# Index preparation split by consumer, and second-half index spreads, copies and one-hot builds rescheduled into the layer loop

A Trainium2 kernel in raw Bass, reviewed for correctness before it was run.

## The reference

~~~python
import numpy as np
import jax
import jax.numpy as jnp
def _softmax(x, axis=-1):
    return jax.nn.softmax(x, axis=axis)
def _gelu(x):
    return jax.nn.gelu(x, approximate=True)
def _silu(x):
    return jax.nn.silu(x)
def _sigmoid(x):
    return jax.nn.sigmoid(x)
def _layernorm(x, axis=-1, eps=1e-05):
    m = jnp.mean(x, axis=axis, keepdims=True)
    v = jnp.var(x, axis=axis, keepdims=True)
    return (x - m) / jnp.sqrt(v + eps)
def _scatter_add(tgt, idx, src, axis=0):
    return tgt.at[idx].add(src)
def _segment_sum(src, seg, n):
    return jax.ops.segment_sum(src, seg, n)
kernel_name = 'mk_rec_standalone_d1_rec_r8_69416d'
def setup_inputs(seed: int=0):
    np.random.seed(seed)
    _w = jnp.asarray
    def _rec_inputs():
        import jax
        import jax.numpy as jnp
        _rk = jax.random.key(seed)
        r_dense = -0.00338568 + 1.0005 * jax.random.normal(jax.random.fold_in(_rk, 1), (2048, 13), jnp.float32)
        r_s0 = jax.random.randint(jax.random.fold_in(_rk, 2), (2048,), 13, 999973, jnp.int32)
        r_s1 = jax.random.randint(jax.random.fold_in(_rk, 3), (2048,), 17, 199980, jnp.int32)
        r_s2 = jax.random.randint(jax.random.fold_in(_rk, 4), (2048,), 9, 99996, jnp.int32)
        r_s3 = jax.random.randint(jax.random.fold_in(_rk, 5), (2048,), 0, 375, jnp.int32)
        r_s4 = jax.random.randint(jax.random.fold_in(_rk, 6), (2048,), 0, 375, jnp.int32)
        r_s5 = jax.random.randint(jax.random.fold_in(_rk, 7), (2048,), 0, 1000, jnp.int32)
        r_s6 = jax.random.randint(jax.random.fold_in(_rk, 8), (2048,), 0, 500, jnp.int32)
        r_s7 = jax.random.randint(jax.random.fold_in(_rk, 9), (2048,), 0, 100, jnp.int32)
        return (r_dense, r_s0, r_s1, r_s2, r_s3, r_s4, r_s5, r_s6, r_s7)
    r_dense, r_s0, r_s1, r_s2, r_s3, r_s4, r_s5, r_s6, r_s7 = _rec_inputs()
    def _L0_rec_setup():
        import jax, jax.numpy as jnp
        import numpy as np
        B = 2048
        D = 64
        ND = 13
        VOCABS = [125000, 25000, 12500, 375, 375, 1000, 500, 100]
        H_IN = (len(VOCABS) + 1) * D
        key = jax.random.key(seed)
        ks = jax.random.split(key, 40)
        inp = {'dense': jax.random.normal(ks[0], (B, ND), jnp.float32)}
        for i, v in enumerate(VOCABS):
            inp[f's{i}'] = jax.random.randint(ks[1 + i], (B,), 0, v)
            inp[f'E{i}'] = jax.random.normal(ks[9 + i], (v, D), jnp.float32) * 0.01
            inp[f'w{i}'] = jax.random.normal(ks[17 + i], (v, 1), jnp.float32) * 0.01
        inp['wc0'] = jax.random.normal(ks[25], (VOCABS[3] * VOCABS[4], 1), jnp.float32) * 0.01
        inp['wc1'] = jax.random.normal(ks[26], (VOCABS[5] * VOCABS[6], 1), jnp.float32) * 0.01
        inp['Wd_deep'] = jax.random.normal(ks[27], (ND, D), jnp.float32) * 0.05
        inp['Wd_wide'] = jax.random.normal(ks[28], (ND, 1), jnp.float32) * 0.05
        inp['W1'] = jax.random.normal(ks[29], (H_IN, 512), jnp.float32) * 0.02
        inp['W2'] = jax.random.normal(ks[30], (512, 256), jnp.float32) * 0.02
        inp['W3'] = jax.random.normal(ks[31], (256, 1), jnp.float32) * 0.02
        inp['bias'] = jnp.zeros((1, 1), jnp.float32)
        return inp
    _L0_rec_all = _L0_rec_setup()
    _L0_rec_in = {k: v for k, v in _L0_rec_all.items() if k in ('E0', 'E1', 'E2', 'E3', 'E4', 'E5', 'E6', 'E7', 'w0', 'w1', 'w2', 'w3', 'w4', 'w5', 'w6', 'w7', 'wc0', 'wc1', 'Wd_deep', 'Wd_wide', 'W1', 'W2', 'W3', 'bias')}
    del _L0_rec_all
    return {'r_dense': r_dense, 'r_s0': r_s0, 'r_s1': r_s1, 'r_s2': r_s2, 'r_s3': r_s3, 'r_s4': r_s4, 'r_s5': r_s5, 'r_s6': r_s6, 'r_s7': r_s7, 'L0_rec_E0': _L0_rec_in['E0'], 'L0_rec_E1': _L0_rec_in['E1'], 'L0_rec_E2': _L0_rec_in['E2'], 'L0_rec_E3': _L0_rec_in['E3'], 'L0_rec_E4': _L0_rec_in['E4'], 'L0_rec_E5': _L0_rec_in['E5'], 'L0_rec_E6': _L0_rec_in['E6'], 'L0_rec_E7': _L0_rec_in['E7'], 'L0_rec_w0': _L0_rec_in['w0'], 'L0_rec_w1': _L0_rec_in['w1'], 'L0_rec_w2': _L0_rec_in['w2'], 'L0_rec_w3': _L0_rec_in['w3'], 'L0_rec_w4': _L0_rec_in['w4'], 'L0_rec_w5': _L0_rec_in['w5'], 'L0_rec_w6': _L0_rec_in['w6'], 'L0_rec_w7': _L0_rec_in['w7'], 'L0_rec_wc0': _L0_rec_in['wc0'], 'L0_rec_wc1': _L0_rec_in['wc1'], 'L0_rec_Wd_deep': _L0_rec_in['Wd_deep'], 'L0_rec_Wd_wide': _L0_rec_in['Wd_wide'], 'L0_rec_W1': _L0_rec_in['W1'], 'L0_rec_W2': _L0_rec_in['W2'], 'L0_rec_W3': _L0_rec_in['W3'], 'L0_rec_bias': _L0_rec_in['bias']}
def reference(r_dense, r_s0, r_s1, r_s2, r_s3, r_s4, r_s5, r_s6, r_s7, L0_rec_E0, L0_rec_E1, L0_rec_E2, L0_rec_E3, L0_rec_E4, L0_rec_E5, L0_rec_E6, L0_rec_E7, L0_rec_w0, L0_rec_w1, L0_rec_w2, L0_rec_w3, L0_rec_w4, L0_rec_w5, L0_rec_w6, L0_rec_w7, L0_rec_wc0, L0_rec_wc1, L0_rec_Wd_deep, L0_rec_Wd_wide, L0_rec_W1, L0_rec_W2, L0_rec_W3, L0_rec_bias):
    import jax
    import jax.numpy as jnp
    def _L0_rec_ref(dense, s0, s1, s2, s3, s4, s5, s6, s7, E0, E1, E2, E3, E4, E5, E6, E7, w0, w1, w2, w3, w4, w5, w6, w7, wc0, wc1, Wd_deep, Wd_wide, W1, W2, W3, bias):
        import jax, jax.numpy as jnp
        import numpy as np
        B = 2048
        D = 64
        ND = 13
        VOCABS = [125000, 25000, 12500, 375, 375, 1000, 500, 100]
        H_IN = (len(VOCABS) + 1) * D
        S = [s0, s1, s2, s3, s4, s5, s6, s7]
        E = [E0, E1, E2, E3, E4, E5, E6, E7]
        w = [w0, w1, w2, w3, w4, w5, w6, w7]
        wide = dense @ Wd_wide
        for si, wi in zip(S, w):
            wide = wide + wi[si]
        wide = wide + wc0[S[3] * VOCABS[4] + S[4]]
        wide = wide + wc1[S[5] * VOCABS[6] + S[6]]
        deep_in = jnp.concatenate([dense @ Wd_deep] + [Ei[si] for Ei, si in zip(E, S)], axis=1)
        h = jax.nn.relu(deep_in @ W1)
        h = jax.nn.relu(h @ W2)
        deep = h @ W3
        return bias + deep + wide
    y = _L0_rec_ref(r_dense, r_s0, r_s1, r_s2, r_s3, r_s4, r_s5, r_s6, r_s7, L0_rec_E0, L0_rec_E1, L0_rec_E2, L0_rec_E3, L0_rec_E4, L0_rec_E5, L0_rec_E6, L0_rec_E7, L0_rec_w0, L0_rec_w1, L0_rec_w2, L0_rec_w3, L0_rec_w4, L0_rec_w5, L0_rec_w6, L0_rec_w7, L0_rec_wc0, L0_rec_wc1, L0_rec_Wd_deep, L0_rec_Wd_wide, L0_rec_W1, L0_rec_W2, L0_rec_W3, L0_rec_bias)
    return y
_drawn_inputs = setup_inputs
def setup_inputs(seed=0):
    import zlib
    import numpy as np
    out = dict(_drawn_inputs(seed))
    spreads = {}
    factors = {'L0_rec_E0': 8.0,
     'L0_rec_E1': 8.0,
     'L0_rec_E2': 8.0,
     'L0_rec_E3': 8.0,
     'L0_rec_E4': 8.0,
     'L0_rec_E5': 8.0,
     'L0_rec_E6': 8.0,
     'L0_rec_E7': 8.0,
     'L0_rec_Wd_deep': 7.114,
     'L0_rec_W1': 5.509,
     'L0_rec_W2': 5.635,
     'L0_rec_W3': 5.254,
     'L0_rec_w0': 22.994,
     'L0_rec_w1': 7.08,
     'L0_rec_w2': 8.0,
     'L0_rec_w3': 8.0,
     'L0_rec_w4': 8.0,
     'L0_rec_w5': 8.0,
     'L0_rec_w6': 8.0,
     'L0_rec_w7': 8.0,
     'L0_rec_wc0': 8.0,
     'L0_rec_wc1': 8.0}
    for name, (base, spread) in spreads.items():
        noise = np.random.default_rng([zlib.crc32(name.encode()), seed]).standard_normal(out[name].shape)
        drawn = base * np.exp(spread * noise) if base else spread * noise
        out[name] = jnp.asarray(drawn.astype(out[name].dtype))
    for name, factor in factors.items():
        out[name] = (out[name] * factor).astype(out[name].dtype)
    return out
~~~

## The kernel before

This version passed the check below.

~~~python
import numpy as np
import concourse.bass as bass
from concourse import mybir
from contextlib import ExitStack
P = 128
BATCH = 2048
D = 64
ND = 13
VOCABS = [125000, 25000, 12500, 375, 375, 1000, 500, 100]
H1, H2 = 512, 256
GATHERED = [0, 1, 2, 5]
LOOKED_UP = [3, 4, 6, 7]
FIELDS = GATHERED + LOOKED_UP
NG, NL, NF = len(GATHERED), len(LOOKED_UP), len(FIELDS)
ROW = D + 1
CROSSES = [(3, 4), (5, 6)]
NX = len(CROSSES)
SPLIT = 3
TILES = BATCH // P
BLOCK = 512
BT = BLOCK // P
BLOCKS = BATCH // BLOCK
PAIR = 2 * BLOCK
PT = 2 * BT
CHUNKS = [-(-VOCABS[f] // P) for f in LOOKED_UP]
CHUNK0 = [sum(CHUNKS[:i]) for i in range(NL)]
NCH = sum(CHUNKS)
GROUPS = [[0, 1], [2, 3]]
NGR = len(GROUPS)
UNITS = NGR * PT
BUILT = [c + n for c, n in zip(CHUNK0, CHUNKS)]
LOOK_BANKS = 3
SPREADS = NL * 2
KB = NF * D // P
TURN_ORDER = [2, 0, 3, 1]
M1, M2 = H1 // P, H2 // P
TURNS = M1 + M2
NROWS = SPLIT * SPLIT * ND
DFOLD = 8
WDENSE_AFTER, FIRST_TURN_AFTER = [10, 12], 12
MERGED = 10
WARM_UP = 8
ONEHOT_SLOTS = [range(0, 3), range(3, 6), range(6, 8), range(8, 11)]
LOOK_SLOTS = [range(0, 0)] * 2 + [range(0, 2), range(2, 4), range(4, 7), range(7, 10), range(10, 12), range(12, 14),
                                  range(14, 16)]
def slot(slots, n):
    return slots[n] if n < len(slots) else range(0)
WDENSE_AFTER, FIRST_TURN_AFTER = [10, 12], 12
MERGED = 10
WARM_UP = 8
SPREAD_SLOTS = [range(0, 3), range(3, 6), range(6, 8)]
ONEHOT_SLOTS = [range(0, 0), range(0, 3), range(3, 6), range(6, 8), range(8, 11)]
LOOK_SLOTS = [range(0, 0)] * 3 + [range(0, 3), range(3, 6), range(6, 9), range(9, 12), range(12, 14),
                                  range(14, 16)]
def slot(slots, n):
    return slots[n] if n < len(slots) else range(0)
def program(nc, index, dense_t, big, small, wc, wd_deep_t, wd_wide, w1, w2, w3, bias, out):
    f32, bf16, f16, i32 = mybir.dt.float32, mybir.dt.bfloat16, mybir.dt.float16, mybir.dt.int32
    f32r = mybir.dt.float32r
    ALU, ACT, AX = mybir.AluOpType, mybir.ActivationFunctionType, mybir.AxisListType
    dense_dram = nc.dram_tensor("dense_dram", (SPLIT, ND, BATCH), bf16, kind="Internal").ap()
    with ExitStack() as ctx:
        def sb(name, shape, dt):
            return ctx.enter_context(nc.sbuf_tensor(name, shape, dt))
        def pb(name, shape):
            return ctx.enter_context(nc.psum_tensor(name, shape, f32))
        def sem(name):
            return ctx.enter_context(nc.semaphore(name))
        idx_raw = sb("idx_raw", [P, NF, TILES], i32)
        idx_f = sb("idx_f", [P, NF + NX, TILES], f32)
        idx_wrap = sb("idx_wrap", [P, NF + NX, TILES], f32)
        idx_sum = sb("idx_sum", [P, NF + NX, TILES], f32)
        vocab = sb("vocab", [P, NF + NX, TILES], f32)
        vocab_last = sb("vocab_last", [P, NF + NX, TILES], f32)
        idx_gather = sb("idx_gather", [P, NG, TILES], i32)
        idx_cross = sb("idx_cross", [P, NX, TILES], i32)
        idx_look = sb("idx_look", [P, NL, TILES], f16)
        idx_bc = sb("idx_bc", [P, NL, PAIR], f16)
        zero = sb("zero", [P, P], f32)
        zero16 = sb("zero16", [P, BLOCK], bf16)
        ident = sb("ident", [P, P], f32)
        ident16 = sb("ident16", [P, P], f16)
        row_id = sb("row_id", [P, max(CHUNKS)], f32)
        table = sb("table", [P, NCH, ROW], f32)
        table_parts = sb("table_parts", [P, NCH, SPLIT, ROW], bf16)
        onehot = sb("onehot", [P, NCH, PAIR], bf16)
        dense_sb = sb("dense_sb", [ND * DFOLD, BATCH // DFOLD], f32)
        dense_parts = sb("dense_parts", [ND * DFOLD, SPLIT, BATCH // DFOLD], bf16)
        dense_stack = sb("dense_stack", [NROWS, BATCH], bf16)
        wd_sb = sb("wd_sb", [D, ND], f32)
        wd_rep = sb("wd_rep", [D, SPLIT * SPLIT, ND], f32)
        take_rest = sb("take_rest", [NROWS, SPLIT - 1], f32)
        w1d_sb = sb("w1d_sb", [D, H1], f32)
        wdense = sb("wdense", [NROWS, H1 + 1], f32)
        wdense_parts = sb("wdense_parts", [NROWS, SPLIT - 1, H1 + 1], bf16)
        wdense_stack = sb("wdense_stack", [NROWS, H1 + 1], bf16)
        w1_sb = sb("w1_sb", [P, KB, H1], f32)
        w1_hi = sb("w1_hi", [P, KB, H1], f32r)
        w1_lo = sb("w1_lo", [P, KB, H1], f32r)
        w2_sb = sb("w2_sb", [P, M1, H2], f32)
        w2_hi = sb("w2_hi", [P, M1, H2], f32r)
        w2_lo = sb("w2_lo", [P, M1, H2], f32r)
        w3_sb = sb("w3_sb", [P, M2], f32)
        bias_sb = sb("bias_sb", [P, 1], f32)
        x = sb("x", [P, TILES, NF * ROW], f32)
        xt_hi = [sb(f"xt_hi{h}", [P, KB, BLOCK], f32r) for h in range(2)]
        xt_lo = [sb(f"xt_lo{h}", [P, KB, BLOCK], f32r) for h in range(2)]
        h1_hi = sb("h1_hi", [P, M1, BLOCK], f32r)
        h1_lo = sb("h1_lo", [P, M1, BLOCK], f32r)
        h2 = sb("h2", [P, M2, BLOCK], f32)
        h2_first = sb("h2_first", [P, BLOCK], f32)
        h2_w3 = sb("h2_w3", [P, BLOCK], f32)
        ones = sb("ones", [P, 1], f32)
        wide = sb("wide", [P, TILES], f32)
        cross = sb("cross", [P, NX, TILES], f32)
        cross_sum = sb("cross_sum", [P, TILES], f32)
        wide_sum = sb("wide_sum", [P, TILES], f32)
        result = sb("result", [P, TILES], f32)
        look_ps = [pb(f"look_ps{k}", [P, BLOCK]) for k in range(LOOK_BANKS)]
        tr_ps = [pb(f"tr_ps{k}", [P, BLOCK]) for k in range(2)]
        mm_ps = [pb(f"mm_ps{k}", [P, BLOCK]) for k in range(2)]
        deep_ps = pb("deep_ps", [P, 2, TILES])
        index_loaded = sem("index_loaded")
        table_loaded = [sem(f"table_loaded{k}") for k in range(2)]
        dense_loaded = sem("dense_loaded")
        wd_loaded = sem("wd_loaded")
        wide_weight_loaded = sem("wide_weight_loaded")
        wd_replicated = sem("wd_replicated")
        take_rest_ready = sem("take_rest_ready")
        ones_ready = sem("ones_ready")
        w1_loaded = sem("w1_loaded")
        w2_loaded = sem("w2_loaded")
        w3_loaded = sem("w3_loaded")
        bias_loaded = sem("bias_loaded")
        zero_ready = sem("zero_ready")
        warm_up_ready = sem("warm_up_ready")
        ident_ready = sem("ident_ready")
        row_id_ready = sem("row_id_ready")
        vocab_ready = sem("vocab_ready")
        index_ready = sem("index_ready")
        index_spread = sem("index_spread")
        index_copied = sem("index_copied")
        wdense_done = sem("wdense_done")
        wdense_copied = sem("wdense_copied")
        table_a_rounded = sem("table_a_rounded")
        table_first_ready = sem("table_first_ready")
        table_rounded, table_rest, table_last = sem("table_rounded"), sem("table_rest"), sem("table_last")
        dense_rounded, dense_rest, dense_last = sem("dense_rounded"), sem("dense_rest"), sem("dense_last")
        wdense_rounded, wdense_rest, wdense_last = sem("wdense_rounded"), sem("wdense_rest"), sem("wdense_last")
        dense_stored = sem("dense_stored")
        dense_stacked = sem("dense_stacked")
        w1_high = sem("w1_high")
        w1_low = sem("w1_low")
        w2_high = sem("w2_high")
        w2_low = sem("w2_low")
        rows_gathered = [[sem(f"rows_gathered{b}_{k}") for k in range(NG // 2)] for b in range(BLOCKS)]
        cross_gathered = sem("cross_gathered")
        onehot_ready = sem("onehot_ready")
        looked_up = sem("looked_up")
        rows_copied = sem("rows_copied")
        rows_summed = sem("rows_summed")
        turned = sem("turned")
        turned_high = sem("turned_high")
        turned_low = sem("turned_low")
        layer_done = sem("layer_done")
        layer1_low = sem("layer1_low")
        layer_high = sem("layer_high")
        dense_wide_done = sem("dense_wide_done")
        h2_used = sem("h2_used")
        h2_summed = sem("h2_summed")
        deep_done = sem("deep_done")
        wide_ready = sem("wide_ready")
        vector_step = sem("vector_step")
        result_ready = sem("result_ready")
        result_stored = sem("result_stored")
        CA = CHUNK0[GROUPS[0][-1]] + CHUNKS[GROUPS[0][-1]]
        table_a, table_a_parts = table[:, 0:CA], [table_parts[:, 0:CA, i, :] for i in range(SPLIT)]
        table_b, table_b_parts = table[:, CA:], [table_parts[:, CA:, i, :] for i in range(SPLIT)]
        dense_in, dense_in_parts = dense_sb[:], [dense_parts[:, i, :] for i in range(SPLIT)]
        def unit(n):
            return n // PT, n % PT
        def halves(b, m):
            return (0, 1) if (b, m) == (BLOCKS - 1, M2 - 1) else (None,)
        def samples(half):
            return slice(0, BLOCK) if half is None else slice(half * BLOCK // 2, (half + 1) * BLOCK // 2)
        def result_bank(n, half=None):
            return tr_ps[0] if half == 1 else mm_ps[n % 2]
        def merged(pair, n):
            return pair == 0 and n < MERGED
        def written(pair, n):
            kind = merged(pair, n)
            count = sum(merged(p, i) == kind for p in range(pair + 1) for i in range(UNITS if p < pair else n + 1))
            return (rows_copied if kind else rows_summed), count
        def turns_after(b, m):
            return [(), (0,), (1,), (), (2,), (3,)][m] if b + 1 < BLOCKS else ()
        def spread_bank(pair, n):
            return (look_ps + tr_ps + mm_ps + tr_ps)[n] if pair == 0 else look_ps[(UNITS + n) % LOOK_BANKS]
        block = ctx.enter_context(nc.Block())
        @block.sync
        def _(sp):
            sp.dma_start(idx_raw[:], index).then_inc(index_loaded, 16)
            sp.dma_start(table[:, 0:CA], small[:, 0:CA]).then_inc(table_loaded[0], 16)
            sp.dma_start(table[:, CA:], small[:, CA:]).then_inc(table_loaded[1], 16)
            sp.dma_start(wd_sb[:], wd_deep_t).then_inc(wd_loaded, 16)
            sp.dma_start(w1d_sb[:], w1[0:D, :]).then_inc(wd_loaded, 16)
            sp.dma_start(dense_sb[:], dense_t.rearrange("k (b n) -> (k b) n", b=DFOLD)).then_inc(dense_loaded, 16)
            sp.dma_start(w1_sb[:], w1[D:, :].rearrange("(k p) n -> p k n", p=P)).then_inc(w1_loaded, 16)
            sp.dma_start(w2_sb[:], w2.rearrange("(k p) n -> p k n", p=P)).then_inc(w2_loaded, 16)
            for r in range(0, NROWS, ND):
                sp.dma_start(wdense[r:r + ND, H1:H1 + 1], wd_wide).then_inc(wide_weight_loaded, 16)
            sp.dma_start(w3_sb[:], w3).then_inc(w3_loaded, 16)
            sp.dma_start(bias_sb[:], bias.to_broadcast([P, 1])).then_inc(bias_loaded, 16)
            sp.wait_ge(dense_last, 1)
            sp.dma_start(dense_dram.rearrange("s k (b n) -> (k b) s n", b=DFOLD), dense_parts[:])\
              .then_inc(dense_stored, 16)
            sp.wait_ge(dense_stored, 16)
            for b in range(SPLIT):
                r = b * SPLIT * ND
                sp.dma_start(dense_stack[r:r + SPLIT * ND, :], dense_dram.rearrange("s k n -> (s k) n"))\
                  .then_inc(dense_stacked, 16)
            sp.wait_ge(result_ready, 1)
            sp.dma_start(out, result[:]).then_inc(result_stored, 16)
            sp.wait_ge(result_stored, 16)
        @block.gpsimd
        def _(pool):
            nc.gpsimd.memset(zero[:], 0.0).then_inc(zero_ready, 1)
            nc.gpsimd.iota(row_id[:], pattern=[[P, max(CHUNKS)]], base=0, channel_multiplier=1,
                           allow_small_or_imprecise_dtypes=True).then_inc(row_id_ready, 1)
            pool.wait_ge(zero_ready, 1)
            for m in (ident16, ident):
                nc.gpsimd.affine_select(out=m[:], in_=zero[:], compare_op=ALU.not_equal, fill=1.0, base=0,
                                        pattern=[[-1, P]], channel_multiplier=1).then_inc(ident_ready, 1)
            nc.gpsimd.memset(ones[:], 1.0).then_inc(ones_ready, 1)
            pool.wait_ge(index_ready, 2)
            for b in range(BLOCKS):
                for pair in range(NG // 2):
                    for t in range(b * BT, (b + 1) * BT):
                        for g in (2 * pair, 2 * pair + 1):
                            nc.gpsimd.indirect_dma_start(
                                out=x[:, t, g * ROW:(g + 1) * ROW], out_offset=None, in_=big[g],
                                in_offset=bass.IndirectOffsetOnAxis(ap=idx_gather[:, g, t:t + 1], axis=0),
                            ).then_inc(rows_gathered[b][pair], 16)
            pool.wait_ge(index_ready, 3)
            for c in range(NX):
                for t in range(TILES):
                    nc.gpsimd.indirect_dma_start(
                        out=cross[:, c, t:t + 1], out_offset=None, in_=wc[c],
                        in_offset=bass.IndirectOffsetOnAxis(ap=idx_cross[:, c, t:t + 1], axis=0),
                    ).then_inc(cross_gathered, 16)
        @block.scalar
        def _(act):
            def copy_spread(pair, n):
                i, h = n // 2, n % 2
                act.wait_ge(index_spread, pair * SPREADS + n + 1)
                if pair and h == 0:
                    act.wait_ge(onehot_ready, BUILT[i])
                nc.scalar.copy(idx_bc[:, i, h * BLOCK:(h + 1) * BLOCK], spread_bank(pair, n)[:])\
                    .then_inc(index_copied, 1)
            def turned_hi(b, q):
                n = b * KB + q
                act.wait_ge(turned, n + 1)
                nc.scalar.copy(xt_hi[b % 2][:, TURN_ORDER[q], :], tr_ps[n % 2][:]).then_inc(turned_high, 1)
            def relu(n, dst, half=None):
                act.wait_ge(layer_done, n + 1 + (half == 1))
                s = samples(half)
                nc.scalar.activation(dst[:, s], result_bank(n, half)[:, s], ACT.Relu).then_inc(layer_high, 1)
            def weight_high(q):
                g = TURN_ORDER[q]
                nc.scalar.copy(w1_hi[:, g, :], w1_sb[:, g, :]).then_inc(w1_high, 1)
            def copy_rows(n):
                k, t = unit(n)
                lo, hi = (NG + GROUPS[k][0]) * ROW, (NG + GROUPS[k][-1] + 1) * ROW
                act.wait_ge(looked_up, n + 1)
                nc.scalar.copy(x[:, t, lo:hi], look_ps[n % LOOK_BANKS][:, 0:hi - lo]).then_inc(rows_copied, 1)
            act.wait_ge(table_loaded[0], 16)
            nc.scalar.copy(table_a_parts[0], table_a).then_inc(table_a_rounded, 1)
            for n in range(4):
                copy_spread(0, n)
            act.wait_ge(table_loaded[1], 16)
            nc.scalar.copy(table_b_parts[0], table_b).then_inc(table_rounded, 1)
            for n in range(4, SPREADS):
                copy_spread(0, n)
            act.wait_ge(wd_loaded, 32)
            nc.scalar.copy(wd_rep[:], wd_sb[:].unsqueeze(1).to_broadcast([D, SPLIT * SPLIT, ND]))\
                .then_inc(wd_replicated, 1)
            act.wait_ge(table_rest, 1)
            nc.scalar.copy(table_b_parts[1], table_b).then_inc(table_rounded, 1)
            copy_rows(0)
            copy_rows(1)
            act.wait_ge(dense_loaded, 16)
            nc.scalar.copy(dense_in_parts[0], dense_in).then_inc(dense_rounded, 1)
            act.wait_ge(w1_loaded, 16)
            weight_high(0)
            copy_rows(2)
            copy_rows(3)
            act.wait_ge(dense_rest, 1)
            nc.scalar.copy(dense_in_parts[1], dense_in).then_inc(dense_rounded, 1)
            copy_rows(4)
            copy_rows(5)
            weight_high(1)
            act.wait_ge(wdense_done, 1)
            nc.scalar.copy(wdense[:, 0:H1], mm_ps[1][0:NROWS, :]).then_inc(wdense_copied, 1)
            act.wait_ge(wdense_copied, 1)
            act.wait_ge(wide_weight_loaded, 16 * SPLIT * SPLIT)
            copy_rows(6)
            copy_rows(7)
            nc.scalar.copy(wdense_parts[:, 0, :], wdense[:]).then_inc(wdense_rounded, 1)
            for n in range(PT, MERGED):
                copy_rows(n)
            act.wait_ge(wdense_rest, 1)
            nc.scalar.copy(wdense_parts[:, 1, :], wdense[:]).then_inc(wdense_rounded, 1)
            turned_hi(0, 0)
            weight_high(2)
            turned_hi(0, 1)
            weight_high(3)
            copy_spread(1, 0)
            turned_hi(0, 2)
            copy_spread(1, 1)
            copy_spread(1, 2)
            turned_hi(0, 3)
            for n in range(3, SPREADS):
                copy_spread(1, n)
            act.wait_ge(w2_loaded, 16)
            nc.scalar.copy(w2_hi[:], w2_sb[:]).then_inc(w2_high, 1)
            for b in range(BLOCKS):
                for m in range(M1):
                    n = b * TURNS + m
                    relu(n, h1_hi[:, m, :])
                    for g in turns_after(b, m):
                        turned_hi(b + 1, g)
                for m in range(M2):
                    if b > 0:
                        act.wait_ge(h2_used, (b - 1) * M2 + m + 1)
                    for half in halves(b, m):
                        relu(b * TURNS + M1 + m, h2[:, m, :], half)
                    for g in turns_after(b, M1 + m):
                        turned_hi(b + 1, g)
        @block.vector
        def _(dve):
            steps = [0]
            def step(ins):
                steps[0] += 1
                ins.then_inc(vector_step, 1)
                dve.wait_ge(vector_step, steps[0])
            nc.vector.memset(zero16[:], 0.0).then_inc(warm_up_ready, 1)
            sizes = [VOCABS[f] for f in FIELDS] + [VOCABS[a] * VOCABS[b] for a, b in CROSSES]
            for k, v in enumerate(sizes):
                nc.vector.memset(vocab[:, k, :], float(v)).then_inc(vocab_ready, 1)
                nc.vector.memset(vocab_last[:, k, :], float(v - 1)).then_inc(vocab_ready, 1)
            dve.wait_ge(index_loaded, 16)
            step(nc.vector.tensor_copy(idx_f[:, 0:NF, :], idx_raw[:]))
            for c, (a, b) in enumerate(CROSSES):
                ins = nc.vector.scalar_tensor_tensor(
                    out=idx_f[:, NF + c, :], in0=idx_f[:, FIELDS.index(a), :], scalar=float(VOCABS[b]),
                    in1=idx_f[:, FIELDS.index(b), :], op0=ALU.mult, op1=ALU.add)
            step(ins)
            dve.wait_ge(vocab_ready, 2 * len(sizes))
            step(nc.vector.scalar_tensor_tensor(out=idx_wrap[:], in0=idx_f[:], scalar=0.0, in1=vocab[:],
                                                op0=ALU.is_lt, op1=ALU.mult))
            step(nc.vector.tensor_tensor(idx_sum[:], idx_wrap[:], idx_f[:], ALU.add))
            for dst, lo, hi in ((idx_look, NG, NF), (idx_gather, 0, NG), (idx_cross, NF, NF + NX)):
                nc.vector.scalar_tensor_tensor(out=dst[:], in0=idx_sum[:, lo:hi], scalar=0.0,
                                               in1=vocab_last[:, lo:hi], op0=ALU.max, op1=ALU.min)\
                    .then_inc(index_ready, 1)
            def build_onehot(pair, chunks):
                for c in chunks:
                    i = max(k for k in range(NL) if CHUNK0[k] <= c)
                    if c == CHUNK0[i]:
                        dve.wait_ge(index_copied, pair * SPREADS + 2 * i + 2)
                    nc.vector.tensor_scalar(
                        onehot[:, c, :], idx_bc[:, i, :], row_id[:, c - CHUNK0[i]:c - CHUNK0[i] + 1],
                        None, ALU.is_equal).then_inc(onehot_ready, 1)
            def weight_low(dst, src, hi, ready, count, done):
                dve.wait_ge(ready, count)
                nc.vector.tensor_tensor(dst, src, hi.bitcast(f32), ALU.subtract).then_inc(done, 1)
            def w1_low_part(q):
                g = TURN_ORDER[q]
                weight_low(w1_lo[:, g, :], w1_sb[:, g, :], w1_hi[:, g, :], w1_high, q + 1, w1_low)
            def sum_parts(pair, n):
                k, t = unit(n)
                group = GROUPS[k]
                dve.wait_ge(looked_up, pair * UNITS + n + 1)
                nc.vector.tensor_reduce(
                    x[:, pair * PT + t, (NG + group[0]) * ROW:(NG + group[-1] + 1) * ROW]
                    .rearrange("p (f n) -> p f n", n=ROW),
                    look_ps[n % LOOK_BANKS][:, 0:len(group) * SPLIT * ROW]
                    .rearrange("p (f c n) -> p f n c", c=SPLIT, n=ROW), AX.X, ALU.add,
                ).then_inc(rows_summed, 1)
            def turned_lo(b, q):
                n, g = b * KB + q, TURN_ORDER[q]
                dve.wait_ge(turned_high, n + 1)
                nc.vector.tensor_tensor(xt_lo[b % 2][:, g, :], tr_ps[n % 2][:], xt_hi[b % 2][:, g, :].bitcast(f32),
                                        ALU.subtract).then_inc(turned_low, 1)
            def relu_lo(b, m):
                n = b * TURNS + m
                dve.wait_ge(layer_high, n + 1)
                nc.vector.scalar_tensor_tensor(out=h1_lo[:, m, :], in0=mm_ps[n % 2][:], scalar=0.0,
                                               in1=h1_hi[:, m, :].bitcast(f32), op0=ALU.max,
                                               op1=ALU.subtract).then_inc(layer1_low, 1)
            def beside(n):
                build, sums = list(slot(ONEHOT_SLOTS, n)), list(slot(LOOK_SLOTS, n))
                for k in range(max(len(build), len(sums))):
                    for q in sums[k:k + 1]:
                        sum_parts(1, q)
                    build_onehot(1, build[k:k + 1])
            def weigh(b):
                if b == 0:
                    dve.wait_ge(w3_loaded, 16)
                dve.wait_ge(layer_high, b * TURNS + M1 + 1)
                nc.vector.tensor_scalar(h2_first[:], h2[:, 0, :], w3_sb[:, 0:1], None, ALU.mult).then_inc(h2_used, 1)
                dve.wait_ge(h2_used, b * M2 + 1)
                if b > 0:
                    dve.wait_ge(deep_done, b)
                for half in halves(b, 1):
                    dve.wait_ge(layer_high, b * TURNS + M1 + 2 + (half == 1))
                    s = samples(half)
                    nc.vector.scalar_tensor_tensor(out=h2_w3[:, s], in0=h2[:, 1, s], scalar=w3_sb[:, 1:2],
                                                   in1=h2_first[:, s], op0=ALU.mult, op1=ALU.add)\
                        .then_inc(h2_used, 1)
            dve.wait_ge(table_a_rounded, 1)
            step(nc.vector.tensor_tensor(table_a, table_a, table_a_parts[0], ALU.subtract))
            step(nc.vector.tensor_copy(table_a_parts[1], table_a))
            nc.vector.tensor_tensor(table_a_parts[2], table_a, table_a_parts[1], ALU.subtract)\
                .then_inc(table_first_ready, 1)
            dve.wait_ge(row_id_ready, 1)
            build_onehot(0, range(0, CA))
            dve.wait_ge(table_rounded, 1)
            nc.vector.tensor_tensor(table_b, table_b, table_b_parts[0], ALU.subtract).then_inc(table_rest, 1)
            build_onehot(0, range(CA, NCH))
            for part in range(1, SPLIT):
                nc.vector.tensor_scalar(take_rest[:, part - 1:part], row_id[0:NROWS, 0:1], float(part * SPLIT * ND), -1.0,
                                        ALU.is_ge, ALU.mult).then_inc(take_rest_ready, 1)
            dve.wait_ge(table_rounded, 2)
            dve.wait_ge(table_rest, 1)
            nc.vector.tensor_tensor(table_b_parts[2], table_b, table_b_parts[1], ALU.subtract).then_inc(table_last, 1)
            dve.wait_ge(dense_rounded, 1)
            nc.vector.tensor_tensor(dense_in, dense_in, dense_in_parts[0], ALU.subtract).then_inc(dense_rest, 1)
            w1_low_part(0)
            dve.wait_ge(dense_rounded, 2)
            dve.wait_ge(dense_rest, 1)
            nc.vector.tensor_tensor(dense_in_parts[2], dense_in, dense_in_parts[1], ALU.subtract).then_inc(dense_last, 1)
            w1_low_part(1)
            for n in range(MERGED, UNITS):
                sum_parts(0, n)
                if n == WDENSE_AFTER[0]:
                    dve.wait_ge(wdense_rounded, 1)
                    dve.wait_ge(take_rest_ready, SPLIT - 1)
                    nc.vector.scalar_tensor_tensor(out=wdense[:], in0=wdense_parts[:, 0, :],
                                                   scalar=take_rest[:, 0:1], in1=wdense[:],
                                                   op0=ALU.mult, op1=ALU.add).then_inc(wdense_rest, 1)
                if n == WDENSE_AFTER[1]:
                    dve.wait_ge(wdense_rounded, 2)
                    dve.wait_ge(wdense_rest, 1)
                    nc.vector.scalar_tensor_tensor(out=wdense_stack[:], in0=wdense_parts[:, 1, :],
                                                   scalar=take_rest[:, 1:2], in1=wdense[:],
                                                   op0=ALU.mult, op1=ALU.add).then_inc(wdense_last, 1)
                if n == FIRST_TURN_AFTER + 1:
                    turned_lo(0, 0)
            turned_lo(0, 1)
            w1_low_part(2)
            turned_lo(0, 2)
            w1_low_part(3)
            turned_lo(0, 3)
            for b in range(BLOCKS):
                for m in range(M1):
                    n = b * TURNS + m
                    relu_lo(b, m)
                    if n == 1:
                        weight_low(w2_lo[:], w2_sb[:], w2_hi[:], w2_high, 1, w2_low)
                    beside(n)
                    if m == 0 and b > 0:
                        weigh(b - 1)
                    for g in turns_after(b, m):
                        turned_lo(b + 1, g)
                for m in range(M2):
                    beside(b * TURNS + M1 + m)
                    for g in turns_after(b, M1 + m):
                        turned_lo(b + 1, g)
            for b in range(BLOCKS):
                for k in range(NG // 2):
                    dve.wait_ge(rows_gathered[b][k], 16 * 2 * BT)
            for pair, n in ((0, MERGED - 1), (1, UNITS - 1)):
                dve.wait_ge(*written(pair, n))
            nc.vector.tensor_reduce(
                wide[:], x[:].rearrange("p t (g n) -> p t g n", n=2 * ROW)[:, :, :, 0:2 * ROW:2 * ROW - 1],
                AX.XY, ALU.add).then_inc(wide_ready, 1)
            dve.wait_ge(wide_ready, 1)
            dve.wait_ge(dense_wide_done, 1)
            step(nc.vector.tensor_tensor(wide[:], wide[:], deep_ps[:, 1, :], ALU.add))
            weigh(BLOCKS - 1)
            dve.wait_ge(cross_gathered, 16 * NX * TILES)
            step(nc.vector.tensor_tensor(cross_sum[:], cross[:, 0, :], cross[:, 1, :], ALU.add))
            dve.wait_ge(bias_loaded, 16)
            step(nc.vector.scalar_tensor_tensor(out=wide_sum[:], in0=cross_sum[:], scalar=bias_sb[:, 0:1],
                                                in1=wide[:], op0=ALU.add, op1=ALU.add))
            dve.wait_ge(deep_done, BLOCKS + 1)
            nc.vector.tensor_tensor(result[:], wide_sum[:], deep_ps[:, 0, :], ALU.add).then_inc(result_ready, 1)
        @block.tensor
        def _(pe):
            def spread_index(pair, n):
                i, h = n // 2, n % 2
                bank = spread_bank(pair, n)
                if pair == 0:
                    before = [k for k in range(n) if spread_bank(0, k) is bank]
                    if before:
                        pe.wait_ge(index_copied, before[-1] + 1)
                elif n >= LOOK_BANKS:
                    pe.wait_ge(index_copied, pair * SPREADS + n - LOOK_BANKS + 1)
                else:
                    pe.wait_ge(*written(0, UNITS - LOOK_BANKS + n))
                for s in range(BT):
                    t = pair * PT + h * BT + s
                    last = nc.tensor.matmul(bank[:, s * P:(s + 1) * P],
                                            idx_look[:, i, t:t + 1].to_broadcast([P, P]), ident16[:],
                                            start=True, stop=True)
                last.then_inc(index_spread, 1)
            def look_up(pair, n):
                k, t = unit(n)
                if n == PT and pair == 0:
                    pe.wait_ge(table_last, 1)
                if n >= LOOK_BANKS:
                    pe.wait_ge(*written(pair, n - LOOK_BANKS))
                else:
                    pe.wait_ge(index_copied, n + 1 if pair == 0 else 2 * SPREADS)
                group = GROUPS[k]
                for i in group:
                    if t == 0:
                        pe.wait_ge(onehot_ready, pair * NCH + BUILT[i])
                    rows = table_parts[:, CHUNK0[i]:CHUNK0[i] + CHUNKS[i], :, :]
                    if merged(pair, n):
                        at = (i - group[0]) * ROW
                        passes = [(c, rows[:, c, p, :]) for c in range(CHUNKS[i]) for p in range(SPLIT)]
                    else:
                        at = (i - group[0]) * SPLIT * ROW
                        passes = [(c, rows[:, c, :, :].rearrange("p c n -> p (c n)")) for c in range(CHUNKS[i])]
                    for q, (c, part) in enumerate(passes):
                        last = nc.tensor.matmul(look_ps[n % LOOK_BANKS][:, at:at + part.shape[-1]],
                                                onehot[:, CHUNK0[i] + c, t * P:(t + 1) * P], part,
                                                start=q == 0, stop=q == len(passes) - 1)
                last.then_inc(looked_up, 1)
            def turn(b, q):
                n, g = b * KB + q, TURN_ORDER[q]
                if g < NG // 2:
                    pe.wait_ge(rows_gathered[b][g], 16 * 2 * BT)
                else:
                    pe.wait_ge(*written(b // 2, (g - NG // 2 + 1) * PT - 1))
                if n >= 2:
                    pe.wait_ge(turned_low, n - 1)
                else:
                    pe.wait_ge(index_copied, SPREADS)
                for s in range(BT):
                    last = nc.tensor.transpose(tr_ps[n % 2][:, s * P:(s + 1) * P],
                                               x[:, b * BT + s, 2 * g * ROW + 1:2 * g * ROW + 1 + 2 * D], ident[:])
                last.then_inc(turned, 1)
            def wait_bank(n):
                if n >= 2:
                    pe.wait_ge(layer_high, n - 1)
                    b, m = (n - 2) // TURNS, (n - 2) % TURNS
                    if m < M1:
                        pe.wait_ge(layer1_low, b * M1 + m + 1)
            def product(dst, w_hi, w_lo, a_hi, a_lo, start, stop):
                nc.tensor.matmul(dst, w_hi, a_hi, start=start, stop=False)
                nc.tensor.matmul(dst, w_hi, a_lo, start=False, stop=False)
                return nc.tensor.matmul(dst, w_lo, a_hi, start=False, stop=stop)
            def layer1(b, m, blocks=range(KB)):
                n = b * TURNS + m
                if 0 in blocks:
                    wait_bank(n)
                    nc.tensor.matmul(mm_ps[n % 2][:], wdense_stack[:, m * P:(m + 1) * P],
                                     dense_stack[:, b * BLOCK:(b + 1) * BLOCK], start=True, stop=False)
                c = slice(m * P, (m + 1) * P)
                for q in blocks:
                    g = TURN_ORDER[q]
                    if b == 0 and m == 0:
                        pe.wait_ge(w1_low, q + 1)
                    if m == 0:
                        pe.wait_ge(turned_low, b * KB + q + 1)
                    last = product(mm_ps[n % 2][:], w1_hi[:, g, c], w1_lo[:, g, c], xt_hi[b % 2][:, g, :],
                                   xt_lo[b % 2][:, g, :], False, q == KB - 1)
                if KB - 1 in blocks:
                    last.then_inc(layer_done, 1)
            def layer2(b, m, half=None):
                n = b * TURNS + M1 + m
                if half != 1:
                    wait_bank(n)
                c, s = slice(m * P, (m + 1) * P), samples(half)
                bank = result_bank(n, half)
                for k in range(M1):
                    if m == 0:
                        pe.wait_ge(layer1_low, b * M1 + k + 1)
                    last = product(bank[:, s], w2_hi[:, k, c], w2_lo[:, k, c], h1_hi[:, k, s],
                                   h1_lo[:, k, s], k == 0, k == M1 - 1)
                last.then_inc(layer_done, 1)
            def layer3(b, half=None):
                pe.wait_ge(h2_used, (b + 1) * M2 + (half == 1))
                if b == 0:
                    pe.wait_ge(ones_ready, 1)
                s = samples(half)
                for at in range(s.start, s.stop, P):
                    t = b * BT + at // P
                    last = nc.tensor.matmul(deep_ps[:, 0, t:t + 1], h2_w3[:, at:at + P], ones[:],
                                            start=True, stop=True)
                last.then_inc(deep_done, 1)
            pe.wait_ge(warm_up_ready, 1)
            for _ in range(WARM_UP):
                nc.tensor.matmul(mm_ps[1][:], zero16[:, 0:P], zero16[:], start=True, stop=True)
            pe.wait_ge(ident_ready, 2)
            pe.wait_ge(index_ready, 1)
            for n in range(SPREADS):
                spread_index(0, n)
            pe.wait_ge(table_first_ready, 1)
            for n in range(UNITS):
                look_up(0, n)
                if n == FIRST_TURN_AFTER:
                    turn(0, 0)
                if n == UNITS - 1:
                    turn(0, 1)
                if n == 1:
                    pe.wait_ge(wd_replicated, 1)
                    pe.wait_ge(index_copied, 7)
                    nc.tensor.matmul(mm_ps[1][0:NROWS, :], wd_rep[:].rearrange("p r k -> p (r k)"), w1d_sb[:],
                                     start=True, stop=True).then_inc(wdense_done, 1)
            pe.wait_ge(wdense_last, 1)
            pe.wait_ge(dense_stacked, 16 * SPLIT)
            layer1(0, 0, range(0, 1))
            spread_index(1, 0)
            turn(0, 2)
            layer1(0, 1, range(0, 1))
            spread_index(1, 1)
            layer1(0, 0, range(1, 2))
            spread_index(1, 2)
            layer1(0, 1, range(1, 2))
            for t in range(TILES):
                last = nc.tensor.matmul(deep_ps[:, 1, t:t + 1], dense_stack[:, t * P:(t + 1) * P],
                                        wdense_stack[:, H1:H1 + 1], start=True, stop=True)
            last.then_inc(dense_wide_done, 1)
            turn(0, 3)
            layer1(0, 0, range(2, 3))
            spread_index(1, 3)
            spread_index(1, 4)
            layer1(0, 1, range(2, 3))
            for n in range(5, SPREADS):
                spread_index(1, n)
            for b in range(BLOCKS):
                for m in range(M1):
                    n = b * TURNS + m
                    layer1(b, m, range(KB - 1, KB) if n < 2 else range(KB))
                    if m == 1 and b > 0:
                        layer3(b - 1)
                    for k in slot(LOOK_SLOTS, n):
                        look_up(1, k)
                    for g in turns_after(b, m):
                        turn(b + 1, g)
                if b == 0:
                    pe.wait_ge(w2_low, 1)
                for m in range(M2):
                    for half in halves(b, m):
                        layer2(b, m, half)
                    for k in slot(LOOK_SLOTS, b * TURNS + M1 + m):
                        look_up(1, k)
                    for q in turns_after(b, M1 + m):
                        turn(b + 1, q)
            for half in range(2):
                layer3(BLOCKS - 1, half)
def kernel(**inputs):
    import concourse.bacc as bacc
    from concourse.bass_utils import run_bass_kernel_spmd
    a = {k: np.ascontiguousarray(v) for k, v in inputs.items()}
    table = {}
    for k, f in enumerate(FIELDS):
        row = [a[f"L0_rec_w{f}"], a[f"L0_rec_E{f}"]]
        table[f] = np.concatenate(row if k % 2 == 0 else row[::-1], axis=1)
    index = np.stack([a[f"r_s{f}"].reshape(TILES, P) for f in FIELDS])
    small = np.concatenate([np.pad(table[f], ((0, -VOCABS[f] % P), (0, 0))) for f in LOOKED_UP])
    w1 = a["L0_rec_W1"].reshape(1 + NF, D, H1)[[0] + [1 + f for f in FIELDS]].reshape(-1, H1)
    arrays = {
        "index": index.transpose(2, 0, 1),
        "dense_t": a["r_dense"].T,
        "small": small.reshape(NCH, P, ROW).transpose(1, 0, 2),
        "wd_deep_t": a["L0_rec_Wd_deep"].T,
        "wd_wide": a["L0_rec_Wd_wide"],
        "w1": w1,
        "w2": a["L0_rec_W2"],
        "w3": a["L0_rec_W3"].reshape(M2, P).T,
        "bias": a["L0_rec_bias"],
    }
    for f in GATHERED:
        arrays[f"rows{f}"] = table[f]
    for c in range(NX):
        arrays[f"wc{c}"] = a[f"L0_rec_wc{c}"]
    arrays = {f"in_{k}_dram": np.ascontiguousarray(v) for k, v in arrays.items()}
    nc = bacc.Bacc("TRN2", target_bir_lowering=False, num_devices=1)
    ap = {k: nc.dram_tensor(k, v.shape, mybir.dt.from_np(v.dtype), kind="ExternalInput").ap()
          for k, v in arrays.items()}
    out = nc.dram_tensor("out_dram", (P, TILES), mybir.dt.float32, kind="ExternalOutput").ap()
    def one(name):
        return ap[f"in_{name}_dram"]
    program(nc, one("index"), one("dense_t"), [one(f"rows{f}") for f in GATHERED], one("small"),
            [one(f"wc{c}") for c in range(NX)], one("wd_deep_t"), one("wd_wide"), one("w1"), one("w2"),
            one("w3"), one("bias"), out)
    r = run_bass_kernel_spmd(nc, [arrays], core_ids=[0])
    return np.ascontiguousarray(r.results[0]["out_dram"].T).reshape(BATCH, 1)
~~~

## The change

The change shortens the path to the first index spread. The look-up and gather indices are now wrapped and clipped straight from `idx_raw`, each with its own semaphore, and the cross indices are computed later, off the critical path. For the second half of the batch, some index spreads and their copies move out of the prologue into per-step slots of the layer loop. The first one-hot chunks and the low part of W2 are prepared before the loop, and the PE warm-up drops from eight matmuls to six.

~~~diff
--- before.py
+++ after.py
@@ -38,17 +38,19 @@
 NROWS = SPLIT * SPLIT * ND
 DFOLD = 8
 WDENSE_AFTER, FIRST_TURN_AFTER = [10, 12], 12
 MERGED = 10
-WARM_UP = 8
-ONEHOT_SLOTS = [range(0, 3), range(3, 6), range(6, 8), range(8, 11)]
+WARM_UP = 6
+SPREAD_SLOTS = [range(5, 7), range(7, 8)]
+ONEHOT_FIRST = range(0, 3)
+ONEHOT_SLOTS = [range(0, 0), range(3, 6), range(6, 9), range(9, 11)]
 LOOK_SLOTS = [range(0, 0)] * 2 + [range(0, 2), range(2, 4), range(4, 7), range(7, 10), range(10, 12), range(12, 14),
                                   range(14, 16)]
 def slot(slots, n):
     return slots[n] if n < len(slots) else range(0)
 WDENSE_AFTER, FIRST_TURN_AFTER = [10, 12], 12
 MERGED = 10
-WARM_UP = 8
+WARM_UP = 6
 SPREAD_SLOTS = [range(0, 3), range(3, 6), range(6, 8)]
 ONEHOT_SLOTS = [range(0, 0), range(0, 3), range(3, 6), range(6, 8), range(8, 11)]
 LOOK_SLOTS = [range(0, 0)] * 3 + [range(0, 3), range(3, 6), range(6, 9), range(9, 12), range(12, 14),
                                   range(14, 16)]
@@ -66,9 +68,9 @@
             return ctx.enter_context(nc.psum_tensor(name, shape, f32))
         def sem(name):
             return ctx.enter_context(nc.semaphore(name))
         idx_raw = sb("idx_raw", [P, NF, TILES], i32)
-        idx_f = sb("idx_f", [P, NF + NX, TILES], f32)
+        idx_pair = sb("idx_pair", [P, NX, TILES], f32)
         idx_wrap = sb("idx_wrap", [P, NF + NX, TILES], f32)
         idx_sum = sb("idx_sum", [P, NF + NX, TILES], f32)
         vocab = sb("vocab", [P, NF + NX, TILES], f32)
         vocab_last = sb("vocab_last", [P, NF + NX, TILES], f32)
@@ -136,9 +138,11 @@
         warm_up_ready = sem("warm_up_ready")
         ident_ready = sem("ident_ready")
         row_id_ready = sem("row_id_ready")
         vocab_ready = sem("vocab_ready")
-        index_ready = sem("index_ready")
+        look_index_ready = sem("look_index_ready")
+        gather_index_ready = sem("gather_index_ready")
+        cross_index_ready = sem("cross_index_ready")
         index_spread = sem("index_spread")
         index_copied = sem("index_copied")
         wdense_done = sem("wdense_done")
         wdense_copied = sem("wdense_copied")
@@ -230,18 +234,18 @@
             for m in (ident16, ident):
                 nc.gpsimd.affine_select(out=m[:], in_=zero[:], compare_op=ALU.not_equal, fill=1.0, base=0,
                                         pattern=[[-1, P]], channel_multiplier=1).then_inc(ident_ready, 1)
             nc.gpsimd.memset(ones[:], 1.0).then_inc(ones_ready, 1)
-            pool.wait_ge(index_ready, 2)
+            pool.wait_ge(gather_index_ready, 1)
             for b in range(BLOCKS):
                 for pair in range(NG // 2):
                     for t in range(b * BT, (b + 1) * BT):
                         for g in (2 * pair, 2 * pair + 1):
                             nc.gpsimd.indirect_dma_start(
                                 out=x[:, t, g * ROW:(g + 1) * ROW], out_offset=None, in_=big[g],
                                 in_offset=bass.IndirectOffsetOnAxis(ap=idx_gather[:, g, t:t + 1], axis=0),
                             ).then_inc(rows_gathered[b][pair], 16)
-            pool.wait_ge(index_ready, 3)
+            pool.wait_ge(cross_index_ready, 1)
             for c in range(NX):
                 for t in range(TILES):
                     nc.gpsimd.indirect_dma_start(
                         out=cross[:, c, t:t + 1], out_offset=None, in_=wc[c],
@@ -316,17 +320,19 @@
             copy_spread(1, 0)
             turned_hi(0, 2)
             copy_spread(1, 1)
             copy_spread(1, 2)
-            turned_hi(0, 3)
-            for n in range(3, SPREADS):
-                copy_spread(1, n)
             act.wait_ge(w2_loaded, 16)
             nc.scalar.copy(w2_hi[:], w2_sb[:]).then_inc(w2_high, 1)
+            turned_hi(0, 3)
+            copy_spread(1, 3)
+            copy_spread(1, 4)
             for b in range(BLOCKS):
                 for m in range(M1):
                     n = b * TURNS + m
                     relu(n, h1_hi[:, m, :])
+                    for k in slot(SPREAD_SLOTS, n):
+                        copy_spread(1, k)
                     for g in turns_after(b, m):
                         turned_hi(b + 1, g)
                 for m in range(M2):
                     if b > 0:
@@ -346,23 +352,20 @@
             sizes = [VOCABS[f] for f in FIELDS] + [VOCABS[a] * VOCABS[b] for a, b in CROSSES]
             for k, v in enumerate(sizes):
                 nc.vector.memset(vocab[:, k, :], float(v)).then_inc(vocab_ready, 1)
                 nc.vector.memset(vocab_last[:, k, :], float(v - 1)).then_inc(vocab_ready, 1)
+            def index_sum(src, lo, hi):
+                step(nc.vector.scalar_tensor_tensor(out=idx_wrap[:, lo:hi], in0=src, scalar=0.0,
+                                                    in1=vocab[:, lo:hi], op0=ALU.is_lt, op1=ALU.mult))
+                step(nc.vector.tensor_tensor(idx_sum[:, lo:hi], idx_wrap[:, lo:hi], src, ALU.add))
+            def index_clip(dst, lo, hi, ready):
+                nc.vector.scalar_tensor_tensor(out=dst[:], in0=idx_sum[:, lo:hi], scalar=0.0,
+                                               in1=vocab_last[:, lo:hi], op0=ALU.max, op1=ALU.min).then_inc(ready, 1)
             dve.wait_ge(index_loaded, 16)
-            step(nc.vector.tensor_copy(idx_f[:, 0:NF, :], idx_raw[:]))
-            for c, (a, b) in enumerate(CROSSES):
-                ins = nc.vector.scalar_tensor_tensor(
-                    out=idx_f[:, NF + c, :], in0=idx_f[:, FIELDS.index(a), :], scalar=float(VOCABS[b]),
-                    in1=idx_f[:, FIELDS.index(b), :], op0=ALU.mult, op1=ALU.add)
-            step(ins)
             dve.wait_ge(vocab_ready, 2 * len(sizes))
-            step(nc.vector.scalar_tensor_tensor(out=idx_wrap[:], in0=idx_f[:], scalar=0.0, in1=vocab[:],
-                                                op0=ALU.is_lt, op1=ALU.mult))
-            step(nc.vector.tensor_tensor(idx_sum[:], idx_wrap[:], idx_f[:], ALU.add))
-            for dst, lo, hi in ((idx_look, NG, NF), (idx_gather, 0, NG), (idx_cross, NF, NF + NX)):
-                nc.vector.scalar_tensor_tensor(out=dst[:], in0=idx_sum[:, lo:hi], scalar=0.0,
-                                               in1=vocab_last[:, lo:hi], op0=ALU.max, op1=ALU.min)\
-                    .then_inc(index_ready, 1)
+            index_sum(idx_raw[:], 0, NF)
+            index_clip(idx_look, NG, NF, look_index_ready)
+            index_clip(idx_gather, 0, NG, gather_index_ready)
             def build_onehot(pair, chunks):
                 for c in chunks:
                     i = max(k for k in range(NL) if CHUNK0[k] <= c)
                     if c == CHUNK0[i]:
@@ -460,14 +463,21 @@
             w1_low_part(2)
             turned_lo(0, 2)
             w1_low_part(3)
             turned_lo(0, 3)
+            for c, (a, b) in enumerate(CROSSES):
+                ins = nc.vector.scalar_tensor_tensor(
+                    out=idx_pair[:, c, :], in0=idx_raw[:, FIELDS.index(a), :], scalar=float(VOCABS[b]),
+                    in1=idx_raw[:, FIELDS.index(b), :], op0=ALU.mult, op1=ALU.add)
+            step(ins)
+            index_sum(idx_pair[:], NF, NF + NX)
+            index_clip(idx_cross, NF, NF + NX, cross_index_ready)
+            weight_low(w2_lo[:], w2_sb[:], w2_hi[:], w2_high, 1, w2_low)
+            build_onehot(1, ONEHOT_FIRST)
             for b in range(BLOCKS):
                 for m in range(M1):
                     n = b * TURNS + m
                     relu_lo(b, m)
-                    if n == 1:
-                        weight_low(w2_lo[:], w2_sb[:], w2_hi[:], w2_high, 1, w2_low)
                     beside(n)
                     if m == 0 and b > 0:
                         weigh(b - 1)
                     for g in turns_after(b, m):
@@ -604,9 +614,9 @@
             pe.wait_ge(warm_up_ready, 1)
             for _ in range(WARM_UP):
                 nc.tensor.matmul(mm_ps[1][:], zero16[:, 0:P], zero16[:], start=True, stop=True)
             pe.wait_ge(ident_ready, 2)
-            pe.wait_ge(index_ready, 1)
+            pe.wait_ge(look_index_ready, 1)
             for n in range(SPREADS):
                 spread_index(0, n)
             pe.wait_ge(table_first_ready, 1)
             for n in range(UNITS):
@@ -638,16 +648,16 @@
             layer1(0, 0, range(2, 3))
             spread_index(1, 3)
             spread_index(1, 4)
             layer1(0, 1, range(2, 3))
-            for n in range(5, SPREADS):
-                spread_index(1, n)
             for b in range(BLOCKS):
                 for m in range(M1):
                     n = b * TURNS + m
                     layer1(b, m, range(KB - 1, KB) if n < 2 else range(KB))
                     if m == 1 and b > 0:
                         layer3(b - 1)
+                    for k in slot(SPREAD_SLOTS, n):
+                        spread_index(1, k)
                     for k in slot(LOOK_SLOTS, n):
                         look_up(1, k)
                     for g in turns_after(b, m):
                         turn(b + 1, g)
~~~

## The check

The check is the build for the chip, then a run in the instruction-level simulator with its race detector on. The run must end, and the outputs must be finite and agree with the reference within bounds. The ways it can end:

A. it passes
B. a data race: two accesses to the same memory (SBUF, PSUM or DRAM) that nothing orders, a PSUM bank conflict among them
C. a semaphore race: a wait that different increments can meet, or an increment or clear that is not ordered with a wait and can change what the wait sees
D. deadlock or hang: instructions wait on each other for ever, whether the build finds the cycle, the simulator stops, or the run times out
E. NaN or inf turns up in an output or on the way
F. wrong values: finite, but they differ from the reference by more than the check allows
G. a read of memory that was never written or still holds another tile's data, or an access out of bounds
H. the build refuses the kernel: no space, an operand or instruction that the hardware rules do not allow, or a check of the builder such as low-precision accumulation
I. the chip stops the program with an error

## The review, before the run

**Which constants are in force (least trust).** The schedule constants are defined twice at module level, and the second block wins. The diff puts `SPREAD_SLOTS = [range(5, 7), range(7, 8)]` and a matching `ONEHOT_SLOTS` in the first block. The second block still says `SPREAD_SLOTS = [range(0, 3), range(3, 6), range(6, 8)]` and `ONEHOT_SLOTS = [range(0, 0), range(0, 3), range(3, 6), range(6, 8), range(8, 11)]`. `SPREAD_SLOTS` was unused before and is now live. Only `ONEHOT_FIRST = range(0, 3)` survives from the first block.

**Counts.** PE issues `spread_index(1, 0..4)` in the prologue, then 0..7 again in the loop, which is 13 spreads instead of 8. ACT likewise copies 0..4 and then 0..7. `index_spread` and `index_copied` end at 21 instead of 16. One-hot chunks 0..2 are built twice, so `onehot_ready` ends at 25 instead of 22. Every wait assumes one pass.

**look_ps.** The prologue spreads use banks 1, 2, 0, 1, 2.
- At n=0 the loop issues `spread_index(1, 0)` again into `look_ps[1]`. Its wait is `written(0, 13)`, satisfied long ago.
- That bank still holds spread (1,3), which ACT reads in `copy_spread(1, 3)`.
- PE's latest knowledge of ACT is `index_copied` 10, from spread (1,4), and `turned_low` 4. The latter comes through `turned_hi(0, 3)`, which ACT issues before `copy_spread(1, 3)`.
- Nothing orders that read before the PE write. This is a PSUM race.
- In the other direction, ACT's repeated `copy_spread(1, 0)` waits for `index_spread` 9, already at 13, so it may read the bank while PE rewrites it.

**idx_bc.** DVE's `build_onehot(1, ONEHOT_FIRST)` reads `idx_bc[:, 0, :]` after `turned_lo(0, 3)`, the cross-index work and `w2_lo`. ACT's repeated copies overwrite that slice after `relu(0)`. They wait only for `onehot_ready` 3, which pair 0 met. `relu(0)` depends on `turned_low` 4, which DVE issues before this build. The read and the write are unordered and probably overlap in time.

**onehot.** `look_up(1, 0)` for its second field waits for `onehot_ready` 11+6=17. The three early builds plus the three repeated ones reach 17 before chunks 3..5 are rebuilt in `beside(2)`. At n=3, PE's `wait_bank` covers only `relu_lo(0, 1)`. PE can therefore read stale one-hots, a race that could also give wrong values.

**Deadlock.** The surplus increments only make thresholds pass early. `copy_spread(1, 6)` needs `onehot_ready` 11, `look_up(1, 0)` needs `index_copied` 16, and the one-hot build of chunk 10 needs `index_copied` 16. All are reached. DVE's earlier wait on `w2_high` is safe because ACT makes that copy before `turned_hi(0, 3)`.

**Index path.** `index_sum` steps after each write before the next read. The later cross slice NF..NF+NX is disjoint from 0..NF in `idx_wrap` and `idx_sum`. `idx_f` has no remaining user. The shapes match. Each ready semaphore has one increment and a wait of 1. Cross values stay below 500,000, exact in fp32. Reading int32 directly in `scalar_tensor_tensor` and `tensor_tensor` is the only new operand form. VectorE converts integer operands to fp32, and f32/bf16 mixes already passed, so only a builder restriction could object.

**Other moves.** The early one-hot build overwrites `onehot` after pair 0's look-ups, since `index_copied` 10 follows PE spread (1,1), which follows all 16 `look_up(0, n)`. The GpSimd cross gather waits on `cross_index_ready` after all row gathers. The shorter warm-up affects only speed. The duplicate spreads touch only `look_ps`, so the open accumulation groups in `mm_ps` are undisturbed. Two more semaphores still fit.

With the first block's constants alone, the spreads would be 0..4, then 5..7, once each. As written, the schedule repeats work under waits that do not protect the repeats.

Chances: A 4%, B 84%, C 2%, D 2%, E 0%, F 4%, G 1%, H 3%, I 0%.
Forecast: B.

## The result

The version failed with a data race.

~~~text
PsumBankConflict: PSUM bank conflict (core 0): PE WRITE(look_ps1) and the earlier Activation READ(look_ps1) both use PSUM bank 1, partitions 0-31, and nothing orders them: the earlier instruction is Activation instruction #40 and engine PE is only synchronized with Activation instructions through #39. Two engines may not access one 2048-byte PSUM bank within the same 32-partition quadrant at the same time, reads included and whether or not their bytes overlap (here partitions 0-127 on Activation and 0-127 on PE): the bank is one single-ported RAM per partition and the hardware does not arbitrate. On trn2 the NEFF runs to completion and NRT reports TRAINIUM_NC_ERROR_TYPE_PSUM_COLLISION (NRT_EXEC_COMPLETED_WITH_ERR, code 1004), a colliding read can return corrupted data and a colliding Activation or DVE write is mostly dropped; measured for every pairing of a PE write, an Activation read or write and a DVE read or write in one block, clean across quadrants and across banks. Order the two with a semaphore wait, or put them on different banks. (neuron-cc's scheduler fences such pairs, in a pass concourse does not run; Tile serializes the accesses to each PSUM bank.)
Prior Instruction I-463 : ACT TensorCopy wait:S[index_spread]>=12 out=[dt.float16@idx_bc_set+1536:[[4096, 128], [1, 512]]] in=[dt.float32@look_ps1_set:[[512, 128], [1, 512]]]  update:S[index_copied]++1
Current Instruction I-1204 :  PE Matmult wait:S[rows_summed]>=4 out=[dt.float32@look_ps1_set:[[512, 128], [1, 128]]] in=[dt.float16@ident16_set:[[128, 128], [1, 128]], dt.float16@idx_look_set+8:[[64, 128], [0, 128]]] start_tensor_calc=True stop_tensor_calc=True tile_size=(128, 128) tile_position=(0, 0) 
~~~

## The repair

A later version passed the same check. Against the failing version:

~~~diff
--- before.py
+++ after.py
@@ -44,15 +44,6 @@
 ONEHOT_FIRST = range(0, 3)
 ONEHOT_SLOTS = [range(0, 0), range(3, 6), range(6, 9), range(9, 11)]
 LOOK_SLOTS = [range(0, 0)] * 2 + [range(0, 2), range(2, 4), range(4, 7), range(7, 10), range(10, 12), range(12, 14),
-                                  range(14, 16)]
-def slot(slots, n):
-    return slots[n] if n < len(slots) else range(0)
-WDENSE_AFTER, FIRST_TURN_AFTER = [10, 12], 12
-MERGED = 10
-WARM_UP = 6
-SPREAD_SLOTS = [range(0, 3), range(3, 6), range(6, 8)]
-ONEHOT_SLOTS = [range(0, 0), range(0, 3), range(3, 6), range(6, 8), range(8, 11)]
-LOOK_SLOTS = [range(0, 0)] * 3 + [range(0, 3), range(3, 6), range(6, 9), range(9, 12), range(12, 14),
                                   range(14, 16)]
 def slot(slots, n):
     return slots[n] if n < len(slots) else range(0)
~~~

## Why

**Cause.** The module defines its schedule constants twice, and the second definition of `SPREAD_SLOTS` is the one in force. The change adds a definition to the first block, `[range(5, 7), range(7, 8)]`. The one in the second block remains `[range(0, 3), range(3, 6), range(6, 8)]`. The new loop lines `for k in slot(SPREAD_SLOTS, n): spread_index(1, k)` and the matching `copy_spread(1, k)` give that constant its first use. PE has already issued `spread_index(1, 0)` to `spread_index(1, 4)` before the loop, so the loop, which spreads 0 to 7, issues 0 to 4 a second time.

**The writer.** The message's PE matmul reads `idx_look_set+8`, which is field 0, tile 8, so it is the first matmul of `spread_index(1, 0)`. Its bank is `look_ps[(16 + 0) % 3]`, `look_ps1`. Its wait is `written(0, 13)`: units 10 to 13 are not merged, which gives `rows_summed` >= 4, as printed.

**The reader.** The ACT copy writes `idx_bc_set+1536`, that is 1·1024 + 512, and waits for `index_spread` >= 12 = 8 + 3 + 1. It is `copy_spread(1, 3)`, and its bank is `look_ps[19 % 3]`, again `look_ps1`. It reads only after spread (1, 3), so the later PE write must be the repeat of spread (1, 0), issued at n=0 of the loop.

**What orders them.** Counting ACT's instructions from the top, the copy in `turned_hi(0, 3)` is number 39 and `copy_spread(1, 3)` is number 40.
- At n=0 PE runs `layer1(0, 0, range(3, 4))`, which waits for `turned_low` 4. DVE raises that in `turned_lo(0, 3)` after `turned_high` 4, so PE knows ACT through 39.
- `spread_index(1, 4)` had given it only `index_copied` 10, which is copy (1, 1).
- The wait in the repeat looks back to the pair-0 sums, because `n < LOOK_BANKS` assumes that the first three spreads of pair 1 come straight after the look-ups.

Nothing covers instruction 40, and the message states exactly this.

**The repair.** It deletes the second block of constants. The line that removes the reported conflict is the second `SPREAD_SLOTS`. With the first one in force, the loop spreads 5 and 6 at n=0 and 7 at n=1, each once. Their waits are `index_copied` 11, 12 and 13, which name copies (1, 2), (1, 3) and (1, 4). Those are the last readers of banks 0, 1 and 2. This is a cure: the repeated writes are gone, and every remaining one waits for its bank's reader.

Deleting the second `ONEHOT_SLOTS` removes a related fault. With it, chunks 0 to 2 are built by `build_onehot(1, ONEHOT_FIRST)` and again in `beside(1)`, which raises `onehot_ready` three too far. No run shows a failure from that alone; by reading, keeping it would leave `look_up(1, 0)` with a wait of 17 that is met before chunks 3 to 5 are rebuilt (not run). Deleting the second `LOOK_SLOTS` moves look-ups 0, 1, 3, 6 and 9 of pair 1 one step earlier, leaves the others where they were, and has no part in the reported conflict. `WDENSE_AFTER`, `FIRST_TURN_AFTER`, `MERGED`, `WARM_UP` and `slot` are identical in both blocks, so their removal changes nothing.

**Not settled.** The run stopped at the first conflict. Whether the repeated copies into `idx_bc`, or the repeated one-hot builds, would be reported next is not run. The repaired version passed with all the constants replaced together.

## On a chip

Yes, it could do harm there: the PSUM page of the Trainium skill gives a PE write against a ScalarE read of one bank and quadrant as a hardware error that ends with status 1004, in which the colliding read can return wrong data. Whether the two accesses would meet in time on a chip is not shown; nothing in the code prevents it.

## The review in hindsight

The review was right on the letter and on the pair. The deciding step was to read the second block of constants as the one in force. It then counted the spreads: "which is 13 spreads instead of 8". From there it named the repeat of `spread_index(1, 0)` in `look_ps[1]` against `copy_spread(1, 3)`. It traced PE's knowledge of ACT to `turned_low` 4 through `turned_hi(0, 3)`, and the tool's "through #39" is that instruction.

Its last remark, that the first block's constants alone would spread 5 to 7 once each, is what the repair puts in force. Two of its further findings, the unordered `idx_bc` overwrite and the early `onehot_ready` count, remain unconfirmed. The words "probably overlap in time" were a guess about speeds and no timing was worked out. The reported conflict depends on neither finding.

## What to carry to other kernels

When a change starts to use a schedule constant, find its last definition in the module and list the indices that each engine will then issue, prologue and loop together, against the number meant. A wait written for one pass over a set of buffers says nothing about a second pass if its semaphore only rises, as here, since its threshold was met long ago. For each PSUM bank, name every reader since the last write and check that the next PE write waits for each reader's increment or for a later one that proves that read complete: the PSUM page of the Trainium skill counts a read on another engine as a collision as much as a write.
